# A change to a kernel

A Trainium2 kernel in raw Bass. Each change is traced through the code before it is run; then its result is given, and at the end why.

## The inputs

From the reference program:

~~~python
kernel_name = 'mk_macaron_d4_jaxref_r8_22bfd1'
~~~

The reference program's inputs, by name, type and shape:

~~~text
L0_attn_x: float32 [4, 1024, 128]
L0_attn_qkv_w: float32 [128, 384]
L0_attn_qkv_b: float32 [384]
L0_attn_out_w: float32 [128, 128]
L0_attn_out_b: float32 [128]
L0_attn_g_attn: float32 [128]
L0_attn_b_attn: float32 [128]
L0_attn_g1: float32 [128]
L0_attn_b1: float32 [128]
L0_attn_g2: float32 [128]
L0_attn_b2: float32 [128]
L0_attn_w_ctx: float32 [128, 128]
L0_attn_w_x: float32 [128, 128]
L0_attn_b_inl: float32 [128]
L0_attn_ff_w1: float32 [128, 512]
L0_attn_ff_b1: float32 [512]
L0_attn_ff_w2: float32 [512, 128]
L0_attn_ff_b2: float32 [128]
L0_ffn_w_gate: float32 [352, 128]
L0_ffn_w_up: float32 [352, 128]
L0_ffn_w_down: float32 [128, 352]
L1_attn_W_qkv: float32 [128, 384]
L1_attn_b_qkv: float32 [384]
L1_attn_W_out: float32 [128, 128]
L1_attn_b_out: float32 [128]
L1_ffn_gate_w: float32 [8, 128]
L1_ffn_gate_up_proj: float32 [8, 1024, 128]
L1_ffn_down_proj: float32 [8, 128, 512]
L2_attn_W_qkv: float32 [128, 384]
L2_attn_W_out: float32 [128, 128]
L2_ffn_shared_w1: float32 [512, 128]
L2_ffn_shared_w2: float32 [128, 512]
L2_ffn_experts_w1: float32 [8, 512, 128]
L2_ffn_experts_w2: float32 [8, 128, 512]
L2_ffn_gate_w: float32 [8, 128]
L3_attn_Wq: float32 [128, 128]
L3_attn_Wk: float32 [128, 128]
L3_attn_Wv: float32 [128, 128]
L3_attn_Wo: float32 [128, 128]
L3_ffn_w1_w: float32 [512, 128]
L3_ffn_w1_s: float32 [512]
L3_ffn_w2_w: float32 [512, 128]
L3_ffn_w2_s: float32 [512]
L3_ffn_h1_w: float32 [512, 512]
L3_ffn_h1_s: float32 [512]
L3_ffn_h2_w: float32 [512, 512]
L3_ffn_h2_s: float32 [512]
L3_ffn_w3_w: float32 [128, 512]
L3_ffn_w3_s: float32 [128]
~~~

## The kernel

This version passes the check below. Parts that the changes do not touch are left out, as marked.

~~~python
from contextlib import ExitStack, contextmanager
import numpy as np
import concourse.bass as bass
from concourse import mybir
F32 = mybir.dt.float32
BF16 = mybir.dt.bfloat16
U32 = mybir.dt.uint32
F32R = mybir.dt.float32r
ALU = mybir.AluOpType
ACT = mybir.ActivationFunctionType
AX = mybir.AxisListType
P = 128
# ... lines 13 to 15 left out
CW = CT * P
# ... lines 17 to 23 left out
    def sem(self, name):
        s = self.stack.enter_context(self.nc.semaphore(f"{self.name}_{name}"))
        self.sems.append(s)
        return s
    def sb(self, name, shape, dt=F32):
        return self.stack.enter_context(self.nc.sbuf_tensor(f"{self.name}_{name}", shape, dt))
# ... lines 30 to 45 left out
        self.eng, self.sem, self.at = eng, sem, 0
    def start(self, value):
        self.base, self.at = value, 0
# ... lines 49 to 66 left out
        mm = pe.matmul(out, lhs[i].bitcast(F32R), rhs[j].bitcast(F32R), start=start and k == 0, stop=stop and k == 2)
# ... lines 68 to 70 left out
class Front:
# ... lines 72 to 92 left out
    def power(self, p, c, u):
        p.wait_ge(self.s_mv, c + 1)
        p.tensor_tensor(self.ve[:, u, :], self.mv[:, u, :, 1], self.g.eps[:, 0:CT], ALU.add).then_inc(self.s_ve, 1)
        p.wait_ge(self.s_ve, c + 1)
        p.tensor_tensor(self.rstd[:, u, :], self.ve[:, u, :], self.g.mhalf[:, 0:CT], ALU.pow).then_inc(self.s_rstd, 1)
# ... lines 98 to 112 left out
    def copy(self, a, c, u, scale=1.0, bias=0.0):
        a.wait_ge(self.s_turned, c + 3)
        a.activation(self.xT[:, u, :], self.psT[:], ACT.Identity, bias=bias, scale=scale).then_inc(self.s_copied, 1)
    def ready(self, pe, c):
        pe.wait_ge(self.s_copied, c + 2)
def moe_stage(nc, g, name, w_up, w_down, gate_w, n_exp, gated, shared, loaded, prefetch=None):
    st = Stage(nc, name, prefetch)
    E, FT = 8, 4
# ... lines 121 to 146 left out
        st.sem(n) for n in ("logits", "up", "silu", "h_ready", "down", "summed", "gate_chain", "weights"))
    s_whi, s_wlo, s_xhi, s_xlo = (st.sem(n) for n in ("w_hi", "w_lo", "x_hi", "x_lo"))
    GATE_OPS, DIFF_OPS = 17, 13
    with st.block() as block:
# ... lines 151 to 161 left out
        def _(pe):
# ... lines 163 to 165 left out
            def body(c, u, last):
# ... lines 167 to 172 left out
                def down(i):
# ... lines 174 to 177 left out
                    for k in range(CT):
                        mm = pe.matmul(ps_d[(u * NE + e) % 2][:, k * P:(k + 1) * P], h[:, i % 2, k * P:(k + 1) * P],
                                       w_down[:, e, j, :], start=(j == 0 and k == 0), stop=(j == FT - 1 and k == CT - 1),
                                       skip_group_check=True)
                    mm.then_inc(s_down, 1)
                for i, (e, j) in enumerate(units):
# ... lines 184 to 188 left out
                    for bank, at in ((ps_g, 0), (ps_u, hid))[:2 if gated else 1]:
                        cut = slice(at + j * P, at + (j + 1) * P)
# ... lines 191 to 199 left out
        def _(a):
# ... lines 201 to 204 left out
            def body(c, u, last):
                for i in range(U):
# ... lines 207 to 213 left out
                    if i == 5:
                        a.wait_ge(s_gate, c * GATE_OPS + 1 + DIFF_OPS)
                        a.activation(w1[:], diff[:], ACT.Sigmoid)
                        a.activation(w2[:], diff[:], ACT.Sigmoid, scale=-1.0).then_inc(s_w, 1)
# ... lines 218 to 221 left out
        def _(v):
# ... lines 223 to 261 left out
            def add(c, u, e):
# ... lines 263 to 269 left out
            def body(c, u, last):
                choose(c)
                weighed = False
                for i, (e, j) in enumerate(units):
                    if gated:
                        v.wait_ge(s_silu, c * U + i + 1)
                        v.wait_ge(s_down, c * U + i + 1)
                        v.tensor_tensor(h[:, i % 2, :], s[:, i % 2, :], ps_u[i % 2][:], ALU.mult).then_inc(s_h, 1)
# ... lines 278 to 289 left out
def ffn3_stage(nc, g, name, w, loaded):
    st = Stage(nc, name)
    FT = 4
# ... lines 293 to 296 left out
    scale = w["f3_scale"]
# ... lines 298 to 313 left out
    with st.block() as block:
# ... lines 315 to 326 left out
        def _(pe):
            pe.sem_inc(f.s_turned, 2)
            pe.sem_inc(s_h[1], FT)
            def pair(c, u, j):
# ... lines 331 to 334 left out
                cut = slice(j * P, (j + 1) * P)
                x = (x_hi[:, u, :], x_lo[:, u, :])
                product(pe, pairs[0][:], [half[:, cut] for half in halves["f3_w1"]], x)
                product(pe, pairs[1][:], [half[:, cut] for half in halves["f3_w2"]], x).then_inc(s_up, 1)
# ... lines 339 to 347 left out
            def down(c):
                pe.wait_ge(s_summed, c + 1)
                for k in range(FT):
                    pe.wait_ge(s_h[2], c * FT + k + 1 + FT)
                    for t in range(CT):
                        mm = pe.matmul(ps_d[:, t * P:(t + 1) * P], h[2][:, k, t * P:(t + 1) * P], w3[:, k, :],
                                       start=(k == 0 and t == 0), stop=(k == FT - 1 and t == CT - 1),
                                       skip_group_check=True)
# ... lines 356 to 375 left out
        def _(a):
            a.sem_inc(f.s_copied, 1)
            a.sem_inc(s_h[2], FT)
            def silu(c, j):
                a.wait_ge(s_up, c * FT + j + 1)
                a.wait_ge(s_h[0], c * FT + j + 1)
                a.activation(s[:, j % 2, :], pairs[0][:], ACT.Silu, scale=scale[:, j:j + 1]).then_inc(s_silu, 1)
            def gelu(c, m, j):
                a.wait_ge(s_mid[m], c * FT + j + 1)
                a.activation(h[m + 1][:, j, :], banks[j][:], ACT.Gelu,
                             scale=scale[:, (m + 2) * FT + j:(m + 2) * FT + j + 1]).then_inc(s_h[m + 1], 1)
# ... lines 387 to 404 left out
        def _(v):
# ... lines 406 to 417 left out
            def hidden(c, j):
                v.wait_ge(s_silu, c * FT + j + 1)
                v.scalar_tensor_tensor(h[0][:, j, :], pairs[1][:], scale[:, FT + j:FT + j + 1], s[:, j % 2, :],
                                       ALU.mult, ALU.mult).then_inc(s_h[0], 1)
# ... lines 422 to 436 left out
            def body(c, u, last):
# ... lines 438 to 450 left out
                v.tensor_tensor(y[:], ps_d[:].rearrange("p (t n) -> p t n", n=P),
                                w["f3_s3"].unsqueeze(1).to_broadcast([P, CT, P]), ALU.mult).then_inc(s_y, 1)
                v.wait_ge(s_y, c + 1)
                xt = tile_of(g.x, c * CT, CT)
                v.scalar_tensor_tensor(xt, y[:], 0.5, xt, ALU.mult, ALU.add).then_inc(s_summed, 1)
# ... lines 456 to 460 left out
class Marks(Chain):
# ... lines 462 to 465 left out
    def round(self, b):
        self.start((b + 1) * self.per)
# ... lines 468 to 470 left out
    def wait(self, eng, b, name):
        eng.wait_ge(self.sem, (b + 1) * self.per + self.marks[name])
    def wait_before(self, eng, b, name):
        eng.wait_ge(self.sem, b * self.per + self.marks[name])
def linear_stage(nc, g, name, w, tables, q_scale, floor, loaded):
    st = Stage(nc, name)
# ... lines 477 to 485 left out
        st.ps(n) for n in ("ps_q", "ps_qs", "ps_k", "ps_ks", "ps_v", "ps_kv", "ps_out"))
    s_q, s_k, s_qe, s_ke, s_v, s_kv, s_num, s_out, s_vec, s_ones = (
        st.sem(n) for n in ("q_up", "k_up", "q_exp", "k_exp", "v_copied", "kv_added", "num", "out_up", "vec", "ones"))
# ... lines 489 to 492 left out
    with st.block() as block:
        @block.vector
        def _(v):
# ... lines 496 to 500 left out
            def body(b, last):
                m.round(b)
                for u in range(2):
# ... lines 504 to 513 left out
                    else:
                        m.mark(f"q{u}", v.tensor_scalar(q2[:, u, :], ps_q[:], 0.0, q_scale, ALU.max, ALU.mult))
                    v.wait_ge(s_k, c + 1)
                    if rope:
                        cos, sin = (tables[n][:, u * CT:(u + 1) * CT, :].unsqueeze(2).to_broadcast(wide) for n in ("cos", "sin"))
                        m.then(v.tensor_tensor(heads(k1[:, u, :]), heads(ps_k[:]), cos, ALU.mult))
                        m.then(v.tensor_tensor(heads(k2[:, u, :]), heads(ps_ks[:]), sin, ALU.mult))
                        m.mark(f"k{u}", v.tensor_tensor(k1[:, u, :], k1[:, u, :], k2[:, u, :], ALU.add))
# ... lines 522 to 527 left out
                    m.mark(f"qf{u}", v.scalar_tensor_tensor(qf[:, u, :], qe[:, u, :], 1.0, q2[:, u, :], ALU.min, ALU.add))
                    v.wait_ge(s_ke, c + 1)
                    v.wait_ge(s_kv, c + 1)
                    m.mark(f"kf{u}", v.scalar_tensor_tensor(kf[:, u, :], ke[:, u, :], 1.0, k2[:, u, :], ALU.min, ALU.add))
                v.wait_ge(s_kv, b * 2 + 4)
                m.then(v.tensor_tensor(kv[:], ps_kv[:, 0:P], g.blocks[:], ALU.mult))
                m.mark("cut", v.tensor_scalar(kz[:], g.blocks[:], ps_kv[:, P:P + 1], None, ALU.mult))
                for a in range(2):
# ... lines 536 to 538 left out
                    m.mark(f"o{a}", v.tensor_tensor(oT[:, a, :], ps_q[:], den[:, a, :], ALU.mult))
                for a in range(2):
                    v.wait_ge(s_out, b * 2 + a + 1)
                    xt = tile_of(g.x, (b * 2 + a) * CT, CT)
                    m.mark(f"x{a}", v.tensor_tensor(xt, ps_out[:].rearrange("p (t n) -> p t n", n=P), xt, ALU.add))
# ... lines 544 to 546 left out
        def _(p):
            f.power(p, 0, 0)
            def body(c, u, last):
                if not last:
                    f.power(p, c + 1, 1 - u)
            over_chunks(p, body)
        @block.tensor
        def _(pe):
# ... lines 555 to 559 left out
            def body(b, last):
                for u in range(2):
                    c = b * 2 + u
                    f.ready(pe, c)
                    m.wait(pe, b, "qf0") if u else m.wait_before(pe, b, "o1")
# ... lines 565 to 568 left out
                    m.wait(pe, b, "kf0") if u else m.wait_before(pe, b, "kf1")
                    pe.wait_ge(s_v, c + 1)
                    outs = [(ps_k, "k"), (ps_ks, "ks"), (ps_v, "v")] if rope else [(ps_k, "k"), (ps_v, "v")]
                    for bank, n in outs:
                        for t in range(CT):
                            mm = pe.matmul(bank[:, t * P:(t + 1) * P], f.xT[:, u, t * P:(t + 1) * P], w[n],
                                           start=(t == 0), stop=(t == CT - 1), skip_group_check=True)
# ... lines 576 to 578 left out
                    m.wait(pe, b, f"kf{u}")
# ... lines 580 to 584 left out
                m.wait(pe, b, "cut")
                for a in range(2):
                    if a:
                        m.wait(pe, b, "o0")
                    pe.matmul(ps_q[:], kv[:], qf[:, a, :], start=True, stop=True)
                    pe.matmul(ps_qs[:], kz[:], qf[:, a, :], start=True, stop=True).then_inc(s_num, 1)
                for a in range(2):
                    m.wait(pe, b, f"o{a}")
                    if a:
                        m.wait(pe, b, "x0")
                    for t in range(CT):
                        mm = pe.matmul(ps_out[:, t * P:(t + 1) * P], oT[:, a, t * P:(t + 1) * P], w["out"],
                                       start=(t == 0), stop=(t == CT - 1), skip_group_check=True)
# ... lines 598 to 600 left out
        def _(a):
# ... lines 602 to 605 left out
            def body(b, last):
                for u in range(2):
                    c = b * 2 + u
                    m.wait(a, b, f"q{u}")
                    a.activation(qe[:, u, :], (q1[:, u, :] if rope else ps_q[:]), ACT.Exp, scale=q_scale).then_inc(s_qe, 1)
                    a.wait_ge(s_k, c + 1)
                    a.wait_ge(s_kv, c + 2)
                    a.activation(v1[:, :, 0:P], ps_v[:].rearrange("p (t n) -> p t n", n=P), ACT.Copy).then_inc(s_v, 1)
                    m.wait(a, b, f"k{u}")
# ... lines 615 to 619 left out
BLOCK = 16
# ... lines 621 to 623 left out
class Fp4:
    VEC_OPS = 7
    def __init__(self, st, g, name, blocks):
        self.g, self.nb = g, blocks
        self.amax = st.sb(f"{name}_amax", [P, blocks])
        self.scale = st.sb(f"{name}_scale", [P, blocks])
# ... lines 630 to 636 left out
    def cut(self, ap, rows):
        return ap[0:rows].rearrange("p (b k) -> p b k", k=BLOCK)
    def scales(self, v, src, r, rows=P, nb=None):
        nb = nb or self.nb
        amax, scale, inv = (t[0:rows, 0:nb] for t in (self.amax, self.scale, self.inverse))
        self.mv.round(r)
        v.wait_ge(self.s_out, r + 1)
        self.mv.then(v.tensor_reduce(amax, src, AX.X, ALU.max, apply_absolute_value=True))
        self.mv.then(v.tensor_scalar(scale, amax, 1.0 / 6.0, 1e-12, ALU.mult, ALU.max))
        self.mv.mark("inverse", v.reciprocal(inv, scale))
    def divide(self, p, src, r, rows=P, nb=None):
        nb = nb or self.nb
        self.mv.wait(p, r, "inverse")
        p.wait_ge(self.s_out, r + 1)
        p.tensor_tensor(self.cut(self.v, rows)[:, 0:nb], src,
                        self.inverse[0:rows, 0:nb].unsqueeze(2).to_broadcast([rows, nb, BLOCK]), ALU.mult).then_inc(self.s_pool, 1)
    def round(self, v, r, rows=P, nb=None):
        nb = nb or self.nb
        a, b = self.v[0:rows, 0:nb * BLOCK], self.magic[0:rows, 0:nb * BLOCK]
        v.wait_ge(self.s_pool, r + 1)
        m = self.mv
        m.then(v.tensor_scalar(b.bitcast(U32), a.bitcast(U32), EXPONENT, None, ALU.bitwise_and))
        m.then(v.tensor_scalar(b, b, 1.0, FP4_MAGIC, ALU.max, ALU.mult))
        m.then(v.scalar_tensor_tensor(a, a, BELOW, b, ALU.mult, ALU.add))
        m.mark("rounded", v.tensor_tensor(a, a, b, ALU.subtract))
        assert m.at == self.VEC_OPS
    def back(self, p, dst, r, rows=P, nb=None):
        nb = nb or self.nb
        self.mv.wait(p, r, "rounded")
        q = self.cut(self.v, rows)[:, 0:nb]
        scale = self.scale[0:rows, 0:nb].unsqueeze(2).to_broadcast([rows, nb, BLOCK])
        if len(dst.shape) == 4:
            t = dst.shape[1]
            q = q.rearrange("p (t b) k -> p t b k", t=t)
            scale = self.scale[0:rows, 0:nb].rearrange("p (t b) -> p t b", t=t).unsqueeze(3).to_broadcast([rows, t, nb // t, BLOCK])
        p.tensor_tensor(dst, q, scale, ALU.mult).then_inc(self.s_out, 1)
# ... lines 673 to 675 left out
def ffn0_weights(nc, g, d, w_up, w_down):
    st = Stage(nc, "fp4w")
# ... lines 678 to 687 left out
    with st.block() as block:
# ... lines 689 to 693 left out
        def _(v):
            fp4.on(v)
            v.wait_ge(s_raw, 16 * len(jobs))
            for i, (_, rows, nb) in enumerate(jobs):
                fp4.scales(v, fp4.cut(raw[i], rows), i, rows, nb)
                fp4.round(v, i, rows, nb)
        @block.gpsimd
        def _(p):
            for i, (_, rows, nb) in enumerate(jobs):
                fp4.divide(p, fp4.cut(raw[i], rows), i, rows, nb)
                fp4.back(p, fp4.cut(q[i], rows), i, rows, nb)
        @block.tensor
        def _(pe):
            for i in range(6):
# ... lines 708 to 711 left out
                pe.transpose(bank[i % 2][:, 0:rows], q[i][0:rows, :], g.ident[0:rows, 0:rows]).then_inc(s_turned, 1)
            fp4.wait_done(pe, 6)
            for k, (at, rows) in enumerate(FFN0_CUTS):
                pe.wait_ge(s_copied, 5 + k)
                pe.transpose(bank[k % 2][0:rows, 0:P], q[6][:, at:at + rows], g.ident[:]).then_inc(s_turned, 1)
# ... lines 717 to 726 left out
def ffn0_stage(nc, g, name, w_up, w_down, prefetch=None):
    st = Stage(nc, name, prefetch)
    f = Front(st, g)
    fx = Fp4(st, g, "zq", CW // BLOCK)
# ... lines 731 to 735 left out
    hT = st.sb("hT", [P, 2, 3 * P])
# ... lines 737 to 741 left out
        st.sem(n) for n in ("up", "silu", "h", "h_turned", "h_copied", "down_tile", "down", "summed", "zeroed"))
# ... lines 743 to 746 left out
    with st.block() as block:
        @block.vector
        def _(v):
# ... lines 750 to 758 left out
            def hidden(c):
                for t in range(CT):
                    v.wait_ge(s_silu, c * CT + t + 1)
                    v.tensor_tensor(h[:, t, :], s[:, t % 2, :], ps_u[t % 2][:, 0:FFN0], ALU.mult).then_inc(s_h, 1)
# ... lines 763 to 768 left out
            fx.round(v, 0)
# ... lines 770 to 772 left out
            fx.round(v, 1)
            fh.round(v, 0)
            def body(c, u, last):
# ... lines 776 to 783 left out
                if left(c) >= 2:
                    fx.round(v, c + 2)
                if left(c) >= 1:
                    fh.round(v, c + 1)
                v.wait_ge(s_down, c + 1)
                xt = tile_of(g.x, c * CT, CT)
                v.scalar_tensor_tensor(xt, ps_d[:].rearrange("p (t n) -> p t n", n=P), 0.5, xt, ALU.mult, ALU.add).then_inc(s_sum, 1)
            over_chunks(v, body)
        @block.gpsimd
        def _(p):
# ... lines 794 to 796 left out
            f.power(p, 0, 0)
            fx.divide(p, blocks(f.xn[:, 0]), 0)
            f.power(p, 1, 1)
# ... lines 800 to 805 left out
            def body(c, u, last):
                if left(c) >= 2:
                    f.power(p, c + 2, u)
# ... lines 809 to 817 left out
        def _(pe):
# ... lines 819 to 833 left out
            def body(c, u, last):
# ... lines 835 to 837 left out
                def down(t):
# ... lines 839 to 841 left out
                    for k, (_, rows) in enumerate(FFN0_CUTS):
                        mm = pe.matmul(ps_d[:, t * P:(t + 1) * P], hT[0:rows, t % 2, k * P:(k + 1) * P], w_down[0:rows, k, :],
                                       start=(t == 0 and k == 0), stop=(t == CT - 1 and k == 2), skip_group_check=True)
                    mm.then_inc(s_down if t == CT - 1 else s_dt, 1)
                for t in range(CT):
                    pe.wait_ge(s_hc, c * CT + t + 1)
                    for k in range(3):
                        mm = pe.transpose(ps_h[:, k * P:(k + 1) * P], hq[:, t, k * P:(k + 1) * P], g.ident[:])
# ... lines 850 to 857 left out
        def _(a):
# ... lines 859 to 868 left out
            def body(c, u, last):
                if left(c) >= 1:
                    silu(c + 1)
                for t in range(CT):
                    a.wait_ge(s_ht, c * CT + t + 3)
                    a.copy(hT[:, t % 2, :], ps_h[:, 0:3 * P]).then_inc(s_hc, 1)
# ... lines 875 to 877 left out
class Steps:
    def __init__(self, sem, names):
        self.sem, self.names, self.per = sem, names, len(names)
    def start(self, eng):
        eng.sem_inc(self.sem, self.per)
    def round(self):
        self.k = 0
    def done(self, name, ins):
        assert self.names[self.k] == name, (self.names[self.k], name)
        self.k += 1
        ins.then_inc(self.sem, 1)
    def wait(self, eng, b, name):
        eng.wait_ge(self.sem, (b + 1) * self.per + self.names.index(name) + 1)
    def wait_before(self, eng, b, name):
        eng.wait_ge(self.sem, b * self.per + self.names.index(name) + 1)
class Norm:
# ... lines 894 to 910 left out
    def power(self, p, r):
        p.wait_ge(self.s_mv, r + 1)
        p.tensor_tensor(self.ve[:], self.mv[:, :, 1], self.g.eps[:, 0:CT], ALU.add).then_inc(self.s_ve, 1)
        p.wait_ge(self.s_ve, r + 1)
        p.tensor_tensor(self.rstd[:], self.ve[:], self.g.mhalf[:, 0:CT], ALU.pow).then_inc(self.s_rstd, 1)
    def apply(self, v, tiles, dst, r):
        v.wait_ge(self.s_rstd, r + 1)
        for k, t in enumerate(tiles):
            last = v.tensor_scalar(dst[k], t, self.mv[:, k, 0:1], self.rstd[:, k:k + 1], ALU.subtract, ALU.mult)
        return last
def qkv_stage(nc, g, name, w, affine, q_parts, k_parts, values, loaded):
    st = Stage(nc, name)
# ... lines 923 to 925 left out
    full = st.sb("full", [P, 2, CW])
    rest = st.sb("rest", [P, 2, 2, CW])
    parts = st.sb("parts", [P, 2, 2, 3, CW], BF16)
# ... lines 929 to 933 left out
    with st.block() as block:
        @block.sync
        def _(sp):
            for s in s_stored:
                sp.sem_inc(s, 32)
            def body(c, u, last):
                for side, dst in enumerate((q_parts, k_parts)):
                    sp.wait_ge(s_third[side], c + 1)
                    sp.wait_ge(s_second[side], c + 1)
                    sp.dma_start(dst[:, :, bass.ds(c * CW, CW)].rearrange("j p t -> p j t"), parts[:, u, side]).then_inc(s_stored[u], 16)
# ... lines 944 to 947 left out
        def _(p):
            def power(c, u):
                f.power(p, c, u)
                if affine:
                    again.power(p, c)
            power(0, 0)
            def body(c, u, last):
                if not last:
                    power(c + 1, 1 - u)
# ... lines 957 to 967 left out
        def _(v):
# ... lines 969 to 974 left out
            def body(c, u, last):
                if not last:
                    normed(v, c + 1, 1 - u)
                for side in range(2):
                    v.wait_ge(s_first[side], c + 2)
                    v.tensor_tensor(rest[:, u, side, :], full[:, side, :], parts[:, u, side, 0, :], ALU.subtract).then_inc(s_rest[side], 1)
                v.wait_ge(s_vup, c + 1)
                v.tensor_tensor(values[:, bass.ds(c * CT, CT), :, 0:HD], ps_v[:].rearrange("p (t h d) -> p t h d", t=CT, d=HD),
                                w["bv"].rearrange("p (h d) -> p h d", d=HD).unsqueeze(1).to_broadcast([P, CT, HEADS, HD]),
                                ALU.add).then_inc(s_vout, 1)
                for side in range(2):
                    v.wait_ge(s_second[side], c + 1)
                    v.tensor_tensor(parts[:, u, side, 2, :], rest[:, u, side, :], parts[:, u, side, 1, :], ALU.subtract).then_inc(s_third[side], 1)
            over_chunks(v, body)
        @block.tensor
        def _(pe):
# ... lines 991 to 994 left out
            def body(c, u, last):
# ... lines 996 to 1000 left out
                for t in range(CT):
                    mm = pe.matmul(ps_v[:, t * P:(t + 1) * P], f.xT[:, u, t * P:(t + 1) * P], w["v"],
                                   start=(t == 0), stop=(t == CT - 1), skip_group_check=True)
# ... lines 1004 to 1008 left out
        def _(a):
# ... lines 1010 to 1016 left out
            def body(c, u, last):
# ... lines 1018 to 1026 left out
                for side in range(2):
                    a.wait_ge(s_rest[side], c + 2)
                    a.activation(parts[:, u, side, 1, :], rest[:, u, side, :], ACT.Copy).then_inc(s_second[side], 1)
# ... lines 1030 to 1035 left out
def core_stage(nc, g, name, causal, q_parts, k_parts, m_dram, k_sb, values, att):
    st = Stage(nc, name)
# ... lines 1038 to 1040 left out
    pr = st.sb("pr", [P, 2, 2, 2, CW])
    vals = st.sb("vals", [P, 2, TPB, GH, 32])
    oT = st.sb("oT", [P, 2, CW])
# ... lines 1044 to 1049 left out
    two = [st.ps(f"two{i}", (P, 2, CW)) for i in range(2)]
    ps_o, ps_x = st.ps("ps_o"), st.ps("ps_x")
    tiles = []
    for h in range(GH):
        for qt in range(TPB):
            keys = (qt + 1) * P if causal else SEQ
            for kc in range(-(-keys // CW)):
                width = min(CW, keys - kc * CW)
                tiles.append((h, qt, kc, width, width - P if causal and (kc + 1) * CW >= keys else None))
    steps = []
    for c in range(2):
        for j in range((c + 1) * CT if causal else TPB):
            steps.append((c, j, max(0, j * P - c * CW) if causal else 0, causal and j >= c * CT))
# ... lines 1063 to 1115 left out
        st.sem(n) for n in ("first", "first_read", "row", "neg", "m_stored", "m_loaded", "second", "exp", "weighed", "moved",
                            "turned", "normed", "recip", "vals", "zero", "ones", "low"))
# ... lines 1118 to 1121 left out
    with st.block() as block:
# ... lines 1123 to 1167 left out
        def _(pe):
# ... lines 1169 to 1171 left out
            def emit(what, k, b, hq):
                n = b * GROUPS + hq
                if what == "first":
# ... lines 1175 to 1178 left out
                    mm = pe.matmul(one[k % 2][:, 0:width], q_sb[:, hq, h, qt * P:(qt + 1) * P],
                                   k_sb[:, hq, h, kc * CW:kc * CW + width], start=True, stop=mask is None)
# ... lines 1181 to 1183 left out
                elif what == "maxima":
                    pe.wait_ge(s_row, n + 1)
                    pe.wait_ge(s_read, n * (N1 + 2) + N1 + 1)
                    pe.matmul(one[0][0:GH * TPB, 0:P], mrow[:], g.ident[:], start=True, stop=True).then_inc(s_first, 2)
                elif what in ("second0", "second1"):
# ... lines 1189 to 1193 left out
                    for i in range(2):
                        h = hp * 2 + i
                        mm = pe.matmul(two[hp][:, i, off:CW], k_sb[:, hq, h, j * P:(j + 1) * P],
                                       q_sb[:, hq, h, c * CW + off:(c + 1) * CW], start=True, stop=not mask)
                        if mask:
                            mm = pe.matmul(two[hp][:, i, off:off + P], g.identb[:], g.mask_k, start=False, stop=True)
                    mm.then_inc(s_second, 1)
                elif what == "weigh":
# ... lines 1202 to 1207 left out
                    for h in range(GH):
                        mm = pe.matmul(ps_o[h * 32:(h + 1) * 32, off:CW], vals[:, hq % 2, j, h, :], pr[:, k % 2, h // 2, h % 2, off:CW],
                                       start=(j == 0), stop=(k in ends), skip_group_check=True)
                    mm.then_inc(s_weighed, 1)
                elif what == "out":
                    pe.wait_ge(s_moved, 2 * n + k + 2)
                    pe.wait_ge(s_normed, 2 * n + k + 1)
                    for t in range(CT):
                        mm = pe.transpose(ps_x[:, t * P:(t + 1) * P], oT[:, k, t * P:(t + 1) * P], g.ident[:])
# ... lines 1217 to 1219 left out
        def _(a):
            a.sem_inc(s_exp, 2)
            a.sem_inc(s_moved, 1)
            def emit(what, k, b, hq):
                n = b * GROUPS + hq
                if what in ("second0", "second1"):
# ... lines 1226 to 1228 left out
                    a.activation(pr[:, k % 2, hp, :, off:CW], two[hp][:, :, off:CW], ACT.Exp, scale=HD ** -0.5).then_inc(s_exp, 1)
                elif what == "move":
# ... lines 1231 to 1235 left out
        def _(v):
# ... lines 1237 to 1241 left out
            def emit(what, k, b, hq):
# ... lines 1243 to 1248 left out
                elif what == "rows":
                    v.wait_ge(s_read, base + N1 + 2)
                    v.tensor_reduce(mrow[:], mx[:], AX.X, ALU.max).then_inc(s_row, 1)
                elif what == "maxima":
# ... lines 1253 to 1255 left out
                    v.tensor_scalar(nm[:, 0, :], turned, -1.0, None, ALU.mult).then_inc(s_neg, 1)
                    v.wait_ge(s_neg, n * 3 + 1)
                    v.scalar_tensor_tensor(left[:], turned, -1.0, nm[:, 0, :], ALU.mult, ALU.subtract).then_inc(s_read, 2)
# ... lines 1259 to 1261 left out
                    v.tensor_tensor(nm[:, 2, :], left[:], nm[:, 1, :], ALU.subtract).then_inc(s_neg, 1)
                elif what == "out":
# ... lines 1264 to 1267 left out
                    v.tensor_tensor(att[:, bass.ds(b * TPB + k * CT, CT), hq * GH * HD:(hq + 1) * GH * HD].rearrange("p t (h d) -> p t h d", d=HD),
                                    heads[:, :, :, 0:HD], rec[:].unsqueeze(3).to_broadcast([P, CT, GH, HD]), ALU.mult).then_inc(s_normed, 1)
            over_groups(v, emit)
def project_stage(nc, g, name, att, w_out, b_out, prefetch=None):
    st = Stage(nc, name, prefetch)
    taken = st.sb("taken", [P, 2, CT, P])
    aT = st.sb("aT", [P, 2, CW])
# ... lines 1275 to 1278 left out
    with st.block() as block:
# ... lines 1280 to 1286 left out
        def _(pe):
            pe.sem_inc(s_turned, 2)
            def turn(c, u):
                pe.wait_ge(s_taken, c + 1)
                pe.wait_ge(s_copied, c + 1)
                for t in range(CT):
                    mm = pe.transpose(ps_t[u][:, t * P:(t + 1) * P], taken[:, u, t, :], g.ident[:])
                mm.then_inc(s_turned, 1)
            turn(0, 0)
            def body(c, u, last):
                if not last:
                    turn(c + 1, 1 - u)
                pe.wait_ge(s_copied, c + 3)
                pe.wait_ge(s_summed, c + 1)
                for t in range(CT):
                    mm = pe.matmul(ps_o[u][:, t * P:(t + 1) * P], aT[:, u, t * P:(t + 1) * P], w_out,
                                   start=(t == 0), stop=(t == CT - 1), skip_group_check=True)
                mm.then_inc(s_up, 1)
            over_chunks(pe, body)
        @block.scalar
        def _(a):
            a.sem_inc(s_copied, 2)
            a.sem_inc(s_up, 2)
            def body(c, u, last):
                a.wait_ge(s_turned, c + 3)
                a.wait_ge(s_up, c + 1)
                a.copy(aT[:, u, :], ps_t[u][:]).then_inc(s_copied, 1)
            over_chunks(a, body)
        @block.vector
        def _(v):
            v.sem_inc(s_summed, 2)
            def body(c, u, last):
                v.wait_ge(s_up, c + 3)
                v.tensor_tensor(y[:, u], ps_o[u][:].rearrange("p (t n) -> p t n", n=P), b_out.unsqueeze(1).to_broadcast([P, CT, P]),
                                ALU.add).then_inc(s_y, 1)
                v.wait_ge(s_y, c + 1)
                xt = tile_of(g.x, c * CT, CT)
                v.tensor_tensor(xt, y[:, u], xt, ALU.add).then_inc(s_summed, 1)
            over_chunks(v, body)
def finish0_stage(nc, g, name, att, w):
    ITERS, DT, FT = 8, 0.1, 4
    st = Stage(nc, name)
    n0, n1, n2 = (Norm(st, g, n) for n in ("norm0", "norm1", "norm2"))
    A, B, C, D = ([st.ps(f"{n}{a}") for a in range(2)] for n in "ABCD")
# ... lines 1331 to 1337 stand in the diff
    ff = [(a, j) for a in two for j in range(FT)]
# ... lines 1339 to 1345 stand in the diff
        vec_names += [f"z{a}"]
# ... lines 1347 to 1358 stand in the diff
        return ap.rearrange("p (t n) -> p t n", n=P)
# ... lines 1360 to 1377 stand in the diff
                    pe.wait_ge(s_taken, b * 2 + a + 1)
                    vec_s.wait_before(pe, b, f"z3{a}")
                    for t in range(CT):
                        mm = pe.transpose(A[a][:, t * P:(t + 1) * P], taken[:, a, t, :], g.ident[:])
                    pe_s.done(f"turn_att{a}", mm)
                for a in two:
                    act_s.wait(pe, b, f"aT{a}")
                    vec_s.wait_before(pe, b, f"y{a}")
                    for t in range(CT):
                        pe.matmul(B[a][:, t * P:(t + 1) * P], aT[:, a, t * P:(t + 1) * P], w["out"], start=(t == 0), stop=(t == CT - 1),
                                  skip_group_check=True)
                    pe_s.done(f"c{a}", pe.matmul(C[a][:], w["out"], aT[:, a, :], start=True, stop=True))
                for a in two:
                    vec_s.wait(pe, b, f"zn{a}")
                    for t in range(CT):
                        mm = pe.transpose(A[a][:, t * P:(t + 1) * P], zn[:, a, t, :], g.ident[:])
                    pe_s.done(f"turn_z{a}", mm)
                for i, a in scan:
                    if i == 0:
                        vec_s.wait(pe, b, f"z2a{a}")
                        act_s.wait(pe, b, f"s{a}")
# ... lines 1399 to 1412 stand in the diff
                    for t in range(CT):
                        mm = pe.transpose(C[a][:, t * P:(t + 1) * P], zn[:, a, t, :], g.ident[:])
                    pe_s.done(f"turn_h{a}", mm)
                def f2(a, j):
                    act_s.wait(pe, b, f"gelu{a}{j}")
                    for t in range(CT):
                        mm = pe.matmul(B[a][:, t * P:(t + 1) * P], h4[:, a, j, t * P:(t + 1) * P], w["ff2"][:, j, :],
                                       start=(j == 0 and t == 0), stop=(j == FT - 1 and t == CT - 1), skip_group_check=True)
                    pe_s.done(f"f2_{a}{j}", mm)
                for k, (a, j) in enumerate(ff):
                    act_s.wait(pe, b, f"hT{a}")
                    if k >= 2:
                        act_s.wait(pe, b, "gelu%d%d" % ff[k - 2])
                    pe_s.done(f"f1_{a}{j}", pe.matmul(D[k % 2][:], w["ff1"][:, j * P:(j + 1) * P], hT[:, a, :], start=True, stop=True))
                    if j:
                        f2(a, j - 1)
                    if j == FT - 1:
                        f2(a, j)
            over_batches(pe, body)
        @block.scalar
        def _(s):
            act_s.start(s)
            def body(b, last):
                act_s.round()
                for a in two:
                    pe_s.wait(s, b, f"turn_att{a}")
                    act_s.done(f"aT{a}", s.activation(aT[:, a, :], A[a][:], ACT.Copy))
                for a in two:
                    pe_s.wait(s, b, f"c{a}")
                    act_s.done(f"cT{a}", s.activation(cT[:, a, :], C[a][:], ACT.Identity, bias=w["b_out_col"]))
# ... lines 1443 to 1452 stand in the diff
                    act_s.done(f"hT{a}", s.activation(hT[:, a, :], C[a][:], ACT.Identity, bias=w["b2"], scale=w["g2"]))
                for k, (a, j) in enumerate(ff):
                    pe_s.wait(s, b, f"f1_{a}{j}")
                    act_s.done(f"gelu{a}{j}", s.activation(h4[:, a, j, :], D[k % 2][:], ACT.Gelu, bias=w["ff_b1"][:, j:j + 1]))
            over_batches(s, body)
# ... lines 1458 to 1463 stand in the diff
            def body(b, last):
                vec_s.round()
                xt = [[flat(tile_of(g.x, (b * 2 + a) * CT + k)) for k in range(CT)] for a in two]
                for a in two:
                    n0.statistics(v, xt[a], b * 2 + a)
                    own(b, f"z{a}", n0.apply(v, xt[a], tiles(z, a), b * 2 + a))
                for a in two:
                    pe_s.wait(v, b, f"c{a}")
                    own(b, f"z2a{a}", v.tensor_tensor(z[:, a], cut(B[a][:]), z[:, a], ALU.add))
                    own(b, f"z2b{a}", v.tensor_tensor(z[:, a], z[:, a], w["b_out"].unsqueeze(1).to_broadcast([P, CT, P]), ALU.add))
                    n1.statistics(v, tiles(z, a), b * 2 + a)
                    vec_s.done(f"zn{a}", n1.apply(v, tiles(z, a), tiles(zn, a), b * 2 + a))
# ... lines 1476 to 1490 stand in the diff
                for a in two:
                    pe_s.wait(v, b, f"f2_{a}{FT - 1}")
                    own(b, f"y{a}", v.tensor_tensor(z[:, a], cut(B[a][:]), z[:, a], ALU.add))
                    xc = tile_of(g.x, (b * 2 + a) * CT, CT)
                    own(b, f"x{a}", v.tensor_tensor(xc, z[:, a], xc, ALU.add))
            over_batches(v, body)
class Globals:
    pass
def build(nc, d, out, parts=None):
    g = Globals()
    with ExitStack() as stack:
        def sb(name, shape, dt=F32):
            return stack.enter_context(nc.sbuf_tensor(name, shape, dt))
        def sem(name):
            return stack.enter_context(nc.semaphore(name))
        g.x = sb("x", [P, TILES, P])
        g.ident = sb("ident", [P, P])
        g.mhalf = sb("minus_half", [P, 8])
        g.eps = sb("eps", [P, 8])
        g.blocks = sb("blocks", [P, P])
        g.identb = sb("ident_bf16", [P, P], BF16)
        g.mask_f = sb("mask_f32", [P, 2, P])
        g.mask = sb("mask", [P, 2, P], BF16)
        g.mask_q, g.mask_k = g.mask[:, 0, :], g.mask[:, 1, :]
        g.falling = sb("falling", [P, CT * 8])
        g.ar1 = sb("arena1", [P, 12800])
        until_layer3 = stack.enter_context(ExitStack())
        g.ar2 = until_layer3.enter_context(nc.sbuf_tensor("arena2", [P, 9224], F32))
        loaded = {}
        def loads(sp, layer, pairs):
            s = loaded[layer][0]
            for dst, src in pairs:
                sp.dma_start(dst, src).then_inc(s, 16)
            loaded[layer][1] += 16 * len(pairs)
        for layer in ("a0", "l1", "l2", "a2", "l3"):
            loaded[layer] = [sem(f"loaded_{layer}"), 0]
        s_first = sem("loaded_first")
        w1_up = g.ar1[:, 0:8192].rearrange("p (e n) -> p e n", e=8)
        w1_down = g.ar1[:, 8192:12288].rearrange("p (e j n) -> p e j n", e=8, j=4)
        w1_gate = g.ar1[:, 12288:12296]
        pairs1 = [(g.ar1[:, 0:8192], d["m1_up"]), (g.ar1[:, 8192:12288], d["m1_down"]), (w1_gate, d["m1_gate"])]
        w2_up = g.ar2[:, 0:4608].rearrange("p (e n) -> p e n", e=9)
# ... lines 1533 to 1568 left out
        cut0 = {n: a0[:, k * P:(k + 1) * P] for k, n in enumerate(("q", "k", "v", "out", "ctx", "x"))}
# ... lines 1570 to 1578 left out
        st = Stage(nc, "start")
        s_set = st.sem("set")
        with st.block() as block:
            @block.sync
            def _(sp):
                sp.dma_start(g.ident[:], d["ident"]).then_inc(s_first, 16)
# ... lines 1585 to 1590 left out
            def _(v):
# ... lines 1592 to 1594 left out
                v.tensor_copy(g.identb[:], g.ident[:]).then_inc(s_set, 1)
# ... lines 1596 to 1606 left out
        for part in todo:
# ... lines 1608 to 1632 left out
            if part == 10:
                linear_stage(nc, g, "attn3", w_a3, None, 1.0, (ALU.add, 1e-6), [loaded["l3"]])
# ... lines 1635 to 1638 left out
        st = Stage(nc, "end")
# ... lines 1640 to 1645 left out
def layout(i):
    c = np.ascontiguousarray
    d = {"x": i["L0_attn_x"]}
    d["ident"] = np.eye(P, dtype=np.float32)
# ... lines 1650 to 1680 left out
    a = {n: i[f"L0_attn_{n}"] for n in ("qkv_w", "qkv_b", "out_w", "out_b", "g_attn", "b_attn", "g1", "b1", "g2", "b2", "w_ctx", "w_x",
                                        "b_inl", "ff_w1", "ff_b1", "ff_w2", "ff_b2")}
    bq, bk, bv = np.split(a["qkv_b"], 3)
    d["a0"] = np.concatenate([a["qkv_w"], a["out_w"], a["w_ctx"], a["w_x"], a["ff_w1"], tiled(a["ff_w2"])], axis=1)
# ... lines 1685 to 1703 left out
~~~

## The check

Each version is built for the chip and then run in the instruction-level simulator with its race detector on. The run must end, and the outputs must be finite and agree with the reference within bounds. A version can fail by a data race, a semaphore race, a deadlock, NaN or inf, wrong values, a read of memory that it has not written, or a refusal by the build. The simulator fills memory that was never written with NaN and refuses most reads of bytes that still belong to an earlier tile.

## Change 1, to the kernel above

~~~diff
--- before.py
+++ after.py
@@ -1331,7 +1331,10 @@
     taken = st.sb("taken", [P, 2, CT, P])
     s_taken = st.sem("taken")
     z, zn = st.sb("z", [P, 2, CT, P]), st.sb("zn", [P, 2, CT, P])
-    aT, cT, sT, vT, uT, hT = (st.sb(n, [P, 2, CW]) for n in ("aT", "cT", "sT", "vT", "uT", "hT"))
+    aT, cT, sT, tT, wT, uT, hT = (st.sb(n, [P, 2, CW]) for n in ("aT", "cT", "sT", "tT", "wT", "uT", "hT"))
+    vT = st.sb("vT", [P, 2, 2, CW])
+    w_x = st.sb("w_x", [P, P])
+    s_wx = st.sem("w_x")
     h4 = st.sb("h4", [P, 2, FT, CW])
     two = range(2)
     scan = [(i, a) for i in range(ITERS) for a in two]
@@ -1339,7 +1342,7 @@
     pe_s = Steps(st.sem("tensor"), [f"turn_att{a}" for a in two] + [f"c{a}" for a in two] + [f"turn_z{a}" for a in two]
                  + [f"u{i}{a}" for i, a in scan] + [f"turn_s{a}" for a in two] + [f"turn_h{a}" for a in two]
                  + [n for a, j in ff for n in ([f"f1_{a}{j}"] + ([f"f2_{a}{j - 1}"] if j else []) + ([f"f2_{a}{j}"] if j == FT - 1 else []))])
-    act_s = Steps(st.sem("scalar"), [f"aT{a}" for a in two] + [f"cT{a}" for a in two] + [f"s{a}" for a in two]
+    act_s = Steps(st.sem("scalar"), [f"aT{a}" for a in two] + [f"cT{a}" for a in two] + [n + str(a) for a in two for n in "st"]
                   + [f"u{i}{a}" for i, a in scan] + [f"hT{a}" for a in two] + [f"gelu{a}{j}" for a, j in ff])
     vec_names = []
     for a in two:
@@ -1347,12 +1350,13 @@
     for a in two:
         vec_names += [f"z2a{a}", f"z2b{a}", f"zn{a}"]
     for i, a in scan:
-        vec_names += [f"d{i}{a}"] + ([f"v{i}{a}"] if i else []) + [f"s{i}{a}"]
+        vec_names += [f"v{i}{a}"] + ([f"w{i}{a}"] if i < ITERS - 1 else [])
     for a in two:
         vec_names += [f"z3{a}", f"hn{a}", f"b{a}"]
     for a in two:
         vec_names += [f"y{a}", f"x{a}"]
     vec_s = Steps(st.sem("vector"), vec_names)
+    pool_s = Steps(st.sem("gpsimd"), [f"t{i}{a}" for i, a in scan])
     def tiles(t, a):
         return [t[:, a, k, :] for k in range(CT)]
     def cut(ap):
@@ -1360,18 +1364,27 @@
     with st.block() as block:
         @block.gpsimd
         def _(p):
+            pool_s.start(p)
             def body(b, last):
-                pe_s.round()
+                pool_s.round()
                 for a in two:
                     pe_s.wait_before(p, b, f"turn_att{a}")
                     p.tensor_copy(taken[:, a], tile_of(att, (b * 2 + a) * CT, CT)).then_inc(s_taken, 1)
-                for n in (n0, n1, n2):
+                for n in (n0, n1):
                     for a in two:
                         n.power(p, b * 2 + a)
+                for i, a in scan:
+                    if i == 0:
+                        act_s.wait(p, b, f"t{a}")
+                    vec_s.wait(p, b, f"w{i}{a}" if i < ITERS - 1 else f"v{i}{a}")
+                    pool_s.done(f"t{i}{a}", p.tensor_tensor(tT[:, a, :], tT[:, a, :], vT[:, a, i % 2, :], ALU.add))
+                for a in two:
+                    n2.power(p, b * 2 + a)
             over_batches(p, body)
         @block.tensor
         def _(pe):
             pe_s.start(pe)
+            pe.wait_ge(s_wx, 1)
             def body(b, last):
                 pe_s.round()
                 for a in two:
@@ -1399,14 +1412,17 @@
                         act_s.wait(pe, b, f"cT{a}")
                     else:
                         act_s.wait(pe, b, f"u{i - 1}{a}")
-                    pe.matmul(B[a][:], w["ctx"], cT[:, a, :], start=True, stop=False)
-                    if i:
-                        vec_s.wait(pe, b, f"s{i - 1}{a}")
-                    pe_s.done(f"u{i}{a}", pe.matmul(B[a][:], w["x"], sT[:, a, :], start=False, stop=True))
+                    if i == 0:
+                        pe.matmul(B[a][:], w["ctx"], cT[:, a, :], start=True, stop=False, skip_group_check=True)
+                        mm = pe.matmul(B[a][:], w["x"], sT[:, a, :], start=False, stop=False, skip_group_check=True)
+                    else:
+                        vec_s.wait(pe, b, f"v{i - 1}{a}")
+                        mm = pe.matmul(B[a][:], w_x[:], vT[:, a, (i - 1) % 2, :], start=False, stop=i == ITERS - 1, skip_group_check=True)
+                    pe_s.done(f"u{i}{a}", mm)
                 for a in two:
-                    vec_s.wait(pe, b, f"s{ITERS - 1}{a}")
+                    pool_s.wait(pe, b, f"t{ITERS - 1}{a}")
                     for t in range(CT):
-                        mm = pe.transpose(A[a][:, t * P:(t + 1) * P], sT[:, a, t * P:(t + 1) * P], g.ident[:])
+                        mm = pe.transpose(A[a][:, t * P:(t + 1) * P], tT[:, a, t * P:(t + 1) * P], g.ident[:])
                     pe_s.done(f"turn_s{a}", mm)
                 for a in two:
                     vec_s.wait(pe, b, f"hn{a}")
@@ -1443,10 +1459,12 @@
                 for a in two:
                     pe_s.wait(s, b, f"turn_z{a}")
                     act_s.done(f"s{a}", s.activation(sT[:, a, :], A[a][:], ACT.Identity, bias=w["b1"], scale=w["g1"]))
+                    act_s.wait(s, b, f"s{a}")
+                    act_s.done(f"t{a}", s.activation(tT[:, a, :], sT[:, a, :], ACT.Copy, scale=100.0))
                 for i, a in scan:
                     pe_s.wait(s, b, f"u{i}{a}")
                     if i:
-                        vec_s.wait(s, b, f"d{i - 1}{a}")
+                        vec_s.wait(s, b, f"v{i - 1}{a}")
                     act_s.done(f"u{i}{a}", s.activation(uT[:, a, :], B[a][:], ACT.Tanh, bias=w["b_inl"]))
                 for a in two:
                     pe_s.wait(s, b, f"turn_h{a}")
@@ -1458,6 +1476,7 @@
         @block.vector
         def _(v):
             vec_s.start(v)
+            v.tensor_scalar(w_x[:], w["x"], DT * DT, None, ALU.mult).then_inc(s_wx, 1)
             def own(b, name, ins):
                 vec_s.done(name, ins)
                 vec_s.wait(v, b, name)
@@ -1476,15 +1495,18 @@
                 for i, a in scan:
                     act_s.wait(v, b, f"u{i}{a}")
                     if i == 0:
-                        own(b, f"d{i}{a}", v.tensor_tensor(vT[:, a, :], uT[:, a, :], sT[:, a, :], ALU.subtract))
+                        own(b, f"v{i}{a}", v.scalar_tensor_tensor(vT[:, a, 0, :], sT[:, a, :], -1.0, uT[:, a, :], ALU.mult, ALU.add))
+                        act_s.wait(v, b, f"t{a}")
                     else:
-                        own(b, f"d{i}{a}", v.tensor_tensor(hT[:, a, :], uT[:, a, :], sT[:, a, :], ALU.subtract))
-                        own(b, f"v{i}{a}", v.scalar_tensor_tensor(vT[:, a, :], vT[:, a, :], 1.0 - DT, hT[:, a, :], ALU.mult, ALU.add))
-                    vec_s.done(f"s{i}{a}", v.scalar_tensor_tensor(sT[:, a, :], vT[:, a, :], DT * DT, sT[:, a, :], ALU.mult, ALU.add))
-                    vec_s.wait(v, b, f"s{i}{a}")
+                        vec_s.wait(v, b, f"w{i - 1}{a}")
+                        own(b, f"v{i}{a}", v.scalar_tensor_tensor(vT[:, a, i % 2, :], wT[:, a, :], DT * DT, uT[:, a, :], ALU.mult, ALU.add))
+                        pool_s.wait(v, b, f"t{i - 1}{a}")
+                    if i < ITERS - 1:
+                        vec_s.done(f"w{i}{a}", v.scalar_tensor_tensor(wT[:, a, :], vT[:, a, i % 2, :], 100.0 * (1.0 - DT) - 1.0, tT[:, a, :],
+                                                                      ALU.mult, ALU.subtract))
                 for a in two:
                     pe_s.wait(v, b, f"turn_s{a}")
-                    own(b, f"z3{a}", v.tensor_tensor(z[:, a], cut(A[a][:]), z[:, a], ALU.add))
+                    own(b, f"z3{a}", v.scalar_tensor_tensor(z[:, a], cut(A[a][:]), DT * DT, z[:, a], ALU.mult, ALU.add))
                     n2.statistics(v, tiles(z, a), b * 2 + a)
                     own(b, f"hn{a}", n2.apply(v, tiles(z, a), tiles(zn, a), b * 2 + a))
                     own(b, f"b{a}", v.tensor_tensor(z[:, a], z[:, a], w["ff_b2"].unsqueeze(1).to_broadcast([P, CT, P]), ALU.add))
~~~

### Trace

1. The diff in order.
- Buffers: `vT` becomes `[P, 2, 2, CW]`; `tT`, `wT`, `w_x` and semaphore `s_wx` are new.
- `act_s` gains `t{a}`. `vec_names` trades `d`/`v`/`s` for `v{i}{a}` and, for i<7, `w{i}{a}`. `pool_s` has 16 names `t{i}{a}`.
- GpSimd: the `n2` power moves behind a new scan of `tT += vT`.
- TensorE: waits on `s_wx`. For i>0 it adds `w_x @ vT` onto bank B[a], and the turn reads `tT`.
- ScalarE: writes `tT = 100*sT`; its `uT` wait moves from `d` to `v`.
- VectorE: writes `w_x`, runs the new recurrence, and scales `z3` by DT*DT.

2. Is the algebra the same? Before: v_i = 0.9 v_{i-1} + u_i - s_i and s_{i+1} = s_i + 0.01 v_i. With t = 100 s, s_i = 0.01(t_{i-1} + v_{i-1}), so v_i = u_i + 0.01(89 v_{i-1} - t_{i-1}). The constant `100.0 * (1.0 - DT) - 1.0` is 89, and `w` reads `tT` before t{i} is added. At i=0, v_0 = u_0 - s_0. The final `z3` multiplies t_8 by 0.01. The values agree.

3. Is B[a] right? i=0 puts ctx·c + x·s_0 with `start=True` on the first matmul. Each i>0 adds 0.01·x·v_{i-1}, which gives x·s_i. The Trainium skill's PSUM page says a matmul without the first flag adds where the bit is set, and that a synchronised read of a partial sum is allowed. No other group starts in B[a] during the scan. TensorE waits for `act_s` u{i-1}{a} before adding, so ScalarE's read and the next write do not meet. All the matmuls carry `skip_group_check=True`. This closes.

4. Do the names match the issue order? `act_s`: s0, t0, s1, t1, and the code issues s then t per a. `vec_s`: v00, w00, v01, w01, ..., v70, v71, with w absent at i=7 in both places. `pool_s.start` adds 16 and each round adds 16. For b=0, t60 is index 12, so its wait is 16+12+1 = 29. The counts agree.

5. Who writes the new buffers first? `w_x` is written by VectorE before its body, and TensorE waits for `s_wx` >= 1. `tT[a]` is written by ScalarE after its own `act_s.wait(s, b, f"s{a}")`; GpSimd and VectorE both wait for t{a}. `wT` is written at i=0 and read at i=1 after a wait on w{i-1}. GpSimd's operands are all SBUF.

6. Is a `vT` slot overwritten too early? v2 writes slot 0. TensorE's read of v0 in u1 precedes u2, on which act u2 and then v2 depend. GpSimd's t0 was waited for by VectorE after v1. In a middle trip, v5 reuses slot 1 from v3: VectorE waited for t3 after v4. For the next batch, v0 reuses slot 0 from v6: t6 is waited for after v7. v1 then reuses slot 1 from v7: t7 is waited for by TensorE before turn_s, and VectorE waits for turn_s. `uT` is guarded by v{i-1}. This closes.

7. Across batches, can ScalarE overwrite `tT` or `sT`? It waits for turn_z of the next batch, which TensorE completes after its turn_s, since matmuls complete in program order. VectorE's read of `sT` lies before zn of the next batch. Both hold.

8. Can the engines block one another? t00 needs w00, w00 needs v00 and act t0, and v00 needs act u00. w10 needs t00. turn_s needs t7, which needs v7. n2's statistics come after turn_s, and `n2.power` now stands after the scan. No cycle.

9. Is GpSimd's own chain on `tT[a]` ordered? Each t{i}{a} reads and rewrites what t{i-1}{a} wrote. First trips: t10 waits for w10, which VectorE issues after `pool_s.wait(v, b, "t00")`. So t00's completion reaches t10 through VectorE. Middle: t40 waits for w40, issued after the wait for t30. Through i=6 the w wait carries the proof.

10. The last trip differs. GpSimd waits for `v70`, not for a w. VectorE's order there is: act u70, w60, v70 with its own wait, and only then `pool_s.wait(v, b, "t60")`. v70 is thus signalled with only t50 and t51 known complete. t70 reads and writes `tT[:, 0, :]`, written by t60, with no wait on t60's completion.

11. Does another edge supply it? act u70 waits for pe u70, which waits for v60 and act u60; none depends on t60. Between t60 and t70 GpSimd runs t61, whose wait is w61, behind t51. For a=1, v71 comes after VectorE's wait on t60 but before its wait on t61, so t71 does not know t61 complete either. GpSimd itself never waits on `pool_s`.

12. Does queue order suffice? The two instructions cover the same partitions, so the cross-core hazard in the Trainium skill's GPSIMD page does not bite here. That page also says completion does not hold back the next Pool instruction. The printed code treats such a dependence as needing a semaphore: `Norm.power` on GpSimd waits for `s_ve` between its add and its pow on the same bytes. In-order issue is therefore not a completion edge for the detector, and t6→t7 is unordered in every batch.

13. Space: the stage grows by 4096 + 8192 + 512 = 12800 bytes per partition. The total cannot be formed from the printed lines, and nothing printed points to exhaustion. ScalarE's Copy with scale 100.0 follows func(scale*in + bias).

14. Weighing: algebra, PSUM accumulation, slots and counts hold. The fault is the final GpSimd update of `tT`, which loses the round trip that every earlier trip gets through w. It is structural, independent of timing. The forecast is a data race on `tT` between t6 and t7; what remains open is whether the detector accepts same-engine order on GpSimd.

Verdict before the run: it fails with a data race (chance of passing: 27 in 100).

### Result

The version failed with a data race.

~~~text
RaceCondition: Single-core race (core 0)
READ(finish0_tT) without proper synchronization with prior op WRITE(finish0_tT) which is Pool instruction #140, but this READ is only synchronized with Pool instructions through #139.
Prior Instruction I-8594 :  PL TensorTensor wait:S[finish0_vector]>=R[Pool_tmp_8591] out=[dt.float32@finish0_tT_set:[[1024, 128], [1, 512]]] in=[dt.float32@finish0_tT_set:[[1024, 128], [1, 512]], dt.float32@finish0_vT_set:[[2048, 128], [1, 512]]] op=AluOpType.add  update:S[finish0_gpsimd]++1
Current Instruction I-8602 :  PL TensorTensor wait:S[finish0_vector]>=R[Pool_tmp_8599] out=[dt.float32@finish0_tT_set:[[1024, 128], [1, 512]]] in=[dt.float32@finish0_tT_set:[[1024, 128], [1, 512]], dt.float32@finish0_vT_set+512:[[2048, 128], [1, 512]]] op=AluOpType.add  update:S[finish0_gpsimd]++1
~~~

## Trying a fix

Steps 10 to 12 found this fault. I-8594 (#140, `vT_set`) is t60; I-8602 (`vT_set+512`) is t70, ordered only through #139, t51. GpSimd needs t6{a}'s completion before t7{a}, for both a; a wait beside that update leaves VectorE's order untouched.

~~~diff
--- before.py
+++ after.py
@@ -1378,4 +1378,6 @@
                         act_s.wait(p, b, f"t{a}")
                     vec_s.wait(p, b, f"w{i}{a}" if i < ITERS - 1 else f"v{i}{a}")
+                    if i == ITERS - 1:
+                        pool_s.wait(p, b, f"t{i - 1}{a}")
                     pool_s.done(f"t{i}{a}", p.tensor_tensor(tT[:, a, :], tT[:, a, :], vT[:, a, i % 2, :], ALU.add))
                 for a in two:
~~~

The wait counts t60 before t70 and t61 before t71; earlier updates already inherit completion through w. Both targets are GpSimd increments issued earlier, so no cycle forms, and no name, count or buffer changes. For b=0 the targets are 29 and 30, after the initial 16. What remains is a fault hidden behind the first, in later batches, in the left-out lines or in rounding from the rescaled recurrence; the traced orders make that unlikely. Chance of passing: 86 in 100.

The patched version passed the check.

The run confirms that waiting for t60 before t70, and for t61 before t71, leaves no race that the check finds; the patched version was not run on a chip. The patch adds the completion order that the detector found missing. It gives up only the freedom of the last update to issue before t6{a} completes. VectorE's existing `pool_s` wait, moved ahead of v7{a}, would be another place to mend.

## Why change 1 failed

The deciding rule comes from the message: issue order on Pool is not synchronization. Before the change the state was updated on VectorE, which followed each `s{i}{a}` with `vec_s.wait(v, b, f"s{i}{a}")`.

On a chip, the Trainium skill's GPSIMD page says core k starts the next instruction once its own share is finished, and its hazard is partitions written by a different core. Both adds cover the same 128 partitions, so likely only the checker objects; not run on a chip.

The trace in hindsight. Step 10 decided it, by setting v70 against VectorE's later wait for t60; step 11 ruled out another edge and found that t71 lacks t61 in the same way. The recounts hold: 16 `pool_s` names, a wait value of 29 for t60 in batch 0, the constant 89, and 12800 bytes of growth. The first result settles the doubt left in step 14: the detector does not accept same-engine order on Pool. Step 12 inferred that from `Norm.power`. The pass of the patched version, which keeps the recurrence and the buffers, bears out the algebra, PSUM accumulation, absence of a cycle, and space; step 13 could form no total from the printed lines.

To carry over. When a GpSimd instruction updates a buffer in place across loop trips and its ordering rides on another engine's signal, check the trip where that signal's name changes: to pass the check, the new signal must also be ordered after the completion of the previous GpSimd update, directly or through a chain of waits on other engines, or GpSimd itself needs a wait that covers that update or an explicit drain between the two.
